# A change to a kernel

A Trainium2 kernel in raw Bass. Each change is traced through the code before it is run; then its result is given, and at the end why.

## The inputs

From the reference program:

~~~python
kernel_name = 'mk_decoder_postln_d1_seqx_r4_81af96'
~~~

The reference program's inputs, by name, type and shape:

~~~text
x: float32 [4, 512, 512]
ctx_2048: float32 [4, 512, 512]
L0_attn_W_K: float32 [16, 128, 512]
L0_attn_W_Q: float32 [16, 128, 512]
L0_attn_W_V: float32 [16, 128, 512]
L0_attn_W_O: float32 [512, 2048]
L0_xattn_gamma: float32 []
L0_ffn_W_g: float32 [2048, 512]
L0_ffn_W_u: float32 [2048, 512]
L0_ffn_W_d: float32 [512, 2048]
~~~

## The kernel

This version passes the check below. Parts that the changes do not touch are left out, as marked.

~~~python
import math
from contextlib import ExitStack
import numpy as np
import concourse.bass as bass
from concourse import mybir
F32 = mybir.dt.float32
F32R = mybir.dt.float32r
BF16 = mybir.dt.bfloat16
ALU = mybir.AluOpType
ACT = mybir.ActivationFunctionType
AX = mybir.AxisListType
P = 128
B, S, D = 4, 512, 512
H, DH = 16, 128
XH, XD = 8, 64
HID = 2048
NT = S // P
NC = D // P
NHT = HID // P
SPLIT = ((0, 0), (0, 1), (1, 0))
# ... lines 21 to 25 left out
class Norm:
    def __init__(self, ctx, nc, name):
        sb = lambda n, shape: ctx.enter_context(nc.sbuf_tensor(f"{name}_{n}", shape, F32))
# ... lines 29 to 32 left out
        sem = lambda n: ctx.enter_context(nc.semaphore(f"{name}_{n}"))
# ... lines 34 to 38 left out
def wait_apart(eng, k, sem, value):
    if not isinstance(value, int):
        if eng.engine not in k.wait_value:
            k.wait_value[eng.engine] = eng.alloc_register("wait_value")
        eng.reg_mov(k.wait_value[eng.engine], value)
        value = k.wait_value[eng.engine]
    eng.wait_ge(k.ready, 1)
    eng.wait_ge(sem, value)
def start_at_one(nc, k, *sems):
    for sem in sems:
        nc.vector.memset(k.unused[:, k.started:k.started + 1], 0.0).then_inc(sem, 1)
        k.started += 1
# ... lines 51 to 54 left out
        last = nc.vector.bn_stats(norm.stats[:, t, :], x)
# ... lines 56 to 58 left out
        last = nc.vector.bn_aggr(norm.mv[:, t, :], norm.stats[:, t, :])
# ... lines 60 to 65 left out
        last = nc.vector.tensor_scalar(outs[t], x, norm.mv[:, t, 0:1], norm.rstd[:, t:t + 1],
                                       ALU.subtract, ALU.mult)
# ... lines 68 to 71 left out
def attention(nc, x_in, wk, wq, wv, wo, wg, wu, wd, acc, wT_ffn, k, norm):
# ... lines 73 to 100 left out
    NPAIR = P * NT * (NT + 1) // 2
    S_BANK = [(0, 0), (0, P), (1, 0), (2, 0)]
    PT_GROUPS = [(0,), (1,), (2, 3)]
    with ExitStack() as ctx:
        sb = lambda n, shape, dt=F32: ctx.enter_context(nc.sbuf_tensor(n, shape, dt))
        sem = lambda n: ctx.enter_context(nc.semaphore(n))
        xT = [sb(f"xT_{p}", [P, NC, B * S], F32R) for p in ("hi", "lo")]
        raw = {n: sb(f"raw_{n}", [P, D]) for n in ("wk", "wq", "wv", "wo")}
        wT = {n: [sb(f"{n}T_{p}", [P, D], F32R) for p in ("hi", "lo")] for n in raw}
        kT = [sb(f"kT_{p}", [P, S], F32R) for p in ("hi", "lo")]
        qT = [sb(f"qT_{p}", [P, S], F32R) for p in ("hi", "lo")]
        vT = sb("vT", [P, S])
        v = [sb(f"v_{p}", [P, S], F32R) for p in ("hi", "lo")]
        probs = sb("probs", [P, NPAIR])
        raw_ffn = sb("raw_ffn", [P, 2, D])
        sign_ffn = sb("sign_ffn", [P, 2, D], BF16)
        pT = [sb(f"pT_{p}", [P, NPAIR], F32R) for p in ("hi", "lo")]
        zT = [sb(f"zT_{p}", [P, S], F32R) for p in ("hi", "lo")]
        low = sb("neg_max", [P, 2, NT])
        total = sb("prob_sum", [P, 2, NT])
        recip = sb("prob_recip", [P, 2, NT])
        banks = [ctx.enter_context(nc.psum_tensor(f"attn_bank{i}", [P, 512], F32)) for i in range(8)]
        proj_bank, score_bank, o_bank, z_bank = banks[0:2], banks[2:5], banks[5:7], banks[7]
# ... lines 124 to 131 left out
        scores_full, logits_ready, exp_done = sem("scores_full"), sem("logits_ready"), sem("exp_done")
        recip_ready = sem("recip_ready")
        pt_full, pt_hi, pt_lo = sem("pt_full"), sem("pt_hi"), sem("pt_lo")
        z_full, z_hi, z_lo = sem("z_full"), sem("z_hi"), sem("z_lo")
# ... lines 136 to 143 left out
        def wait_bank(pe, h, b, name, last):
            i = ORDER[last].index((b, name)) - 2
            if i >= 0:
                pb, pn = ORDER[last][i]
                if pn in WHOLE:
                    pe.wait_ge(proj_hi, full_count(h, pb, pn, last))
                else:
                    pe.wait_ge(proj_lo, lo_count(h, pb, pn, last))
            else:
                pe.wait_ge(proj_lo, h * LO_HEAD + (LO_START + i + 1))
        dest = {"k": kT, "q": qT, "v": v, **wT}
        with nc.Block() as block:
            @block.sync
            def _(sp):
# ... lines 158 to 176 left out
                def next_ffn(h, last):
                    sp.wait_ge(signed, h * 2 + 1)
                    load_d(h)
                    if not last:
                        sp.wait_ge(signed, h * 2 + 2)
                        load_gu(h + 1)
                load_gu(0)
                with sp.Fori(0, H - 2) as h:
                    next_ffn(h, False)
                    sp.wait_ge(proj_full, full_count(h, 2, "wv", False))
                    for n, w in (("wk", wk), ("wq", wq), ("wv", wv)):
                        sp.dma_start(raw[n][:], w[bass.ds(h + 2, 1), :, :].rearrange("o h d -> (o h) d")).then_inc(qkv_loaded, 16)
                    sp.wait_ge(proj_full, full_count(h, B - 1, "wo", False))
                    sp.dma_start(raw["wo"][:].rearrange("p (c f) -> p c f", f=DH),
                                 wo_v[:, :, bass.ds((h + 2) * DH, DH)]).then_inc(wo_loaded, 16)
# ... lines 192 to 198 left out
            def _(pe):
# ... lines 200 to 216 left out
                def scores():
                    for t in range(NT):
                        bank, col = S_BANK[t]
# ... lines 220 to 222 left out
                        if t > 0:
                            last.then_inc(scores_full, 1)
# ... lines 225 to 253 left out
                def step(h, b, last):
                    more = not (last and b == B - 1)
                    nb = (b + 1) % B
# ... lines 257 to 263 left out
                    pe.wait_ge(exp_done, i * NT + NT)
                    for g, js in enumerate(PT_GROUPS):
                        for j in js:
                            for t in range(j, NT):
                                at = pt_at[j] - pt_at[js[0]] + (t - j) * P
                                lt = nc.tensor.transpose(score_bank[g][:, at:at + P],
                                                         probs[:, s_at[t] + j * P:s_at[t] + (j + 1) * P], k.ident[:])
                        lt.then_inc(pt_full, 1)
# ... lines 272 to 279 left out
                    if b < 2:
# ... lines 281 to 283 left out
                        bank = bank_of(b, name, last)[:].bitcast(BF16)
                        for m in range((2, 1)[b]):
                            for c in range(NC):
                                at = (m * NC + c) * P
                                lt = nc.tensor.transpose(bank[:, at:at + P], sign_ffn[:, m, c * P:(c + 1) * P], k.ident16[:])
                        lt.then_inc(proj_full, 1)
# ... lines 290 to 295 left out
                    for j in range(NT):
                        if j < len(PT_GROUPS):
                            pe.wait_ge(pt_lo, i * len(PT_GROUPS) + (j + 1))
# ... lines 299 to 303 left out
                    last_mm.then_inc(z_full, 1)
# ... lines 305 to 328 left out
            def _(act):
                def hi(out, bank, cols, done):
                    nc.scalar.copy(out, bank[:, 0:cols]).then_inc(done, 1)
                def exps(i, par):
                    for t in range(NT):
                        cols = slice(s_at[t], s_at[t] + (t + 1) * P)
                        act.wait_ge(logits_ready, i * NT + (t + 1))
                        nc.scalar.activation(probs[:, cols], probs[:, cols], ACT.Exp, bias=low[:, par, t:t + 1], scale=-1.0,
                                             accum_out=total[:, par, t:t + 1]).then_inc(exp_done, 1)
# ... lines 338 to 349 left out
                def step(h, b, last):
                    more = not (last and b == B - 1)
                    i = h * B + b
                    if b < 2:
                        act.wait_ge(ffn_loaded, h * 48 + (32, 48)[b])
                        if b == 1:
                            act.wait_ge(proj_full, full_count(h, 0, "ffn_gu", last))
                        n = (2, 1)[b]
                        nc.scalar.activation(sign_ffn[:, 0:n, :], raw_ffn[:, 0:n, :], ACT.Sign).then_inc(signed, 1)
                    if more:
                        group(h, b, "k", last)
                        group(h, b, "q", last)
                    for g, js in enumerate(PT_GROUPS):
                        act.wait_ge(pt_full, i * len(PT_GROUPS) + (g + 1))
                        cols = sum(P * (NT - j) for j in js)
                        hi(pT[0][:, pt_at[js[0]]:pt_at[js[0]] + cols], score_bank[g], cols, pt_hi)
                    if more:
                        group(h, b, "vT", last)
                    if b == 2 and not last:
                        for name in ("wk", "wq", "wv"):
                            group(h, b, name, last)
                    if b == 0:
                        act.wait_ge(proj_full, full_count(h, b, "ffn_gu", last))
                        bank = bank_of(b, "ffn_gu", last)[:].bitcast(BF16).rearrange("p (m c f) -> p m c f", m=2, f=P)
                        nc.scalar.copy(gT[:, :, bass.ds(h * P, P)], bank[:, 0, :, :])
                        nc.scalar.copy(uT[:, :, bass.ds(h * P, P)], bank[:, 1, :, :]).then_inc(proj_hi, 1)
                    if b == 1:
                        act.wait_ge(proj_full, full_count(h, b, "ffn_d", last))
                        nc.scalar.copy(dT[:, bass.ds(h * D, D)], bank_of(b, "ffn_d", last)[:].bitcast(BF16)[:, 0:D]).then_inc(proj_hi, 1)
                    act.wait_ge(z_full, i + 1)
                    hi(zT[0][:], z_bank, S, z_hi)
                    if more:
                        exps(i + 1, (b + 1) % 2)
                        group(h, b, "v", last)
                    if b == B - 1 and not last:
                        group(h, b, "wo", last)
                with act.Fori(0, H - 1) as h:
                    for b in range(B):
                        step(h, b, False)
                for b in range(B):
                    step(H - 1, b, True)
            @block.vector
            def _(dve):
                def lo(parts, bank, at, cols, done):
                    nc.vector.tensor_tensor(parts[1][:, at:at + cols], bank[:, 0:cols], parts[0][:, at:at + cols].bitcast(F32),
                                            ALU.subtract).then_inc(done, 1)
                def rows_of_scores(i, par):
                    for t in range(NT):
                        bank, col = S_BANK[t]
                        wait_apart(dve, k, scores_full, i * 3 + (bank + 1))
                        n = (t + 1) * P
                        nc.vector.tensor_tensor_reduce(
                            out=probs[:, s_at[t]:s_at[t] + n], in0=score_bank[bank][:, col:col + n],
                            in1=k.mask[:, S - n:S], scale=-SCALE, scalar=3.0e38, op0=ALU.add, op1=ALU.min,
                            accum_out=low[:, par, t:t + 1]).then_inc(logits_ready, 1)
                start_at_one(nc, k, o_added)
                for t in range(B * NT):
                    dve.wait_ge(xt_hi, t + 1)
                    cols = slice(t * P, (t + 1) * P)
                    nc.vector.tensor_tensor(xT[1][:, :, cols], X_BANK[t % len(X_BANK)][:].rearrange("p (c n) -> p c n", n=P),
                                            xT[0][:, :, cols].bitcast(F32), ALU.subtract).then_inc(xt_lo, 1)
                for n, name in enumerate(START):
                    if name == "v":
                        rows_of_scores(0, 0)
                    if name != "vT":
                        dve.wait_ge(proj_hi, n + 1)
                        lo(dest[name], proj_bank[n % 2], 0, 512, proj_lo)
                def group(h, b, name, last):
                    dve.wait_ge(proj_hi, full_count(h, b, name, last))
                    lo(dest[name], bank_of(b, name, last), 0, 512, proj_lo)
                def step(h, b, last):
                    more = not (last and b == B - 1)
                    i = h * B + b
                    par = b % 2
                    if more:
                        group(h, b, "k", last)
                        group(h, b, "q", last)
                    dve.wait_ge(exp_done, i * NT + NT)
                    nc.vector.reciprocal(recip[:, par, :], total[:, par, :]).then_inc(recip_ready, 1)
                    for g, js in enumerate(PT_GROUPS):
                        dve.wait_ge(pt_hi, i * len(PT_GROUPS) + (g + 1))
                        lo(pT, score_bank[g], pt_at[js[0]], sum(P * (NT - j) for j in js), pt_lo)
                    if b == 2 and not last:
                        for name in ("wk", "wq", "wv"):
                            group(h, b, name, last)
                    dve.wait_ge(z_hi, i + 1)
                    lo(zT, z_bank, 0, S, z_lo)
                    if more:
                        rows_of_scores(i + 1, (b + 1) % 2)
                    dve.wait_ge(recip_ready, i + 1)
                    for t in range(NT):
                        dve.wait_ge(o_full, i * NT + (t + 1))
                        nc.vector.scalar_tensor_tensor(out=acc[:, b * NT + t, :], in0=O_BANK[t][:], scalar=recip[:, par, t:t + 1],
                                                       in1=acc[:, b * NT + t, :], op0=ALU.mult, op1=ALU.add).then_inc(o_added, 1)
                    if more:
                        group(h, b, "v", last)
                    if b == B - 1 and not last:
                        group(h, b, "wo", last)
                    if last:
                        dve.wait_ge(o_added, i * NT + (NT + 1))
                        tiles = [acc[:, b * NT + t, :] for t in range(NT)]
                        norm_stats(nc, dve, k, norm, tiles, LN_EPS, b, first=(b == 0))
                        norm_apply(nc, dve, norm, tiles, tiles, b)
                with dve.Fori(0, H - 1) as h:
                    for b in range(B):
                        step(h, b, False)
                for b in range(B):
# ... lines 457 to 482 stand in the diff
        x_hi, x_lo = sem("xn_hi"), sem("xn_lo")
        vt_full, vt_hi, vt_lo = sem("xvt_full"), sem("xvt_hi"), sem("xvt_lo")
        scores_full, max_ready, exp_done = sem("xscores_full"), sem("xmax_ready"), sem("xexp_done")
# ... lines 486 to 518 stand in the diff
                    nc.gpsimd.tensor_scalar(cp[par][0][:], twice[par][:], 1.0, 1.0, ALU.mult, ALU.mult).then_inc(cp_hi, 1)
# ... lines 520 to 707 stand in the diff
    with ExitStack() as ctx:
        sb = lambda n, shape, dt=F32: ctx.enter_context(nc.sbuf_tensor(n, shape, dt))
        sem = lambda n: ctx.enter_context(nc.semaphore(n))
        wdT = sb("wdT_f32r", [P, NHT * D], F32R)
        xhat = sb("xhat", [P, NT, D])
        scaled = sb("scaled", [P, NT, D])
        xq = sb("xq", [P, NT, D], BF16)
        xqT = sb("xqT", [P, NC, S], BF16)
        amax = sb("amax", [P, NT])
        steps = sb("levels_per_unit", [P, NT])
        step_next = sb("quant_step_next", [P, NT])
        step_now = sb("quant_step_now", [P, NT])
        spread = sb("spread_step", [P, NT, P])
        row_step = sb("row_step", [P, S])
        gate = [sb(f"gate{i}", [P, S]) for i in range(2)]
        silu = [sb(f"silu{i}", [P, S]) for i in range(2)]
        prod = [sb(f"prod{i}", [P, S]) for i in range(2)]
        pT = [[sb(f"prod{i}_{p}", [P, S], F32R) for p in ("hi", "lo")] for i in range(2)]
        g_bank = [ctx.enter_context(nc.psum_tensor(f"g_bank{i}", [P, 512], F32)) for i in range(2)]
        u_bank = [ctx.enter_context(nc.psum_tensor(f"u_bank{i}", [P, 512], F32)) for i in range(2)]
        y_bank = [ctx.enter_context(nc.psum_tensor(f"y_bank{i}", [P, 512], F32)) for i in range(4)]
        amax_ready, steps_a, steps_ready, scaled_ready, spread_ready = (
            sem("amax_ready"), sem("quant_recip"), sem("steps_ready"), sem("scaled_ready"), sem("spread_ready"))
        wd_ready = sem("wd_ready")
        xq_ready, step_kept = sem("xq_ready"), sem("step_kept")
        row_full, row_ready = sem("row_full"), sem("row_ready")
        xqt_full, xqt_ready = sem("xqt_full"), sem("xqt_ready")
        gu_full, gate_ready, silu_ready, prod_ready = sem("gu_full"), sem("gate_ready"), sem("silu_ready"), sem("prod_ready")
        p_hi, p_lo, down_done = sem("p_hi"), sem("p_lo"), sem("down_done")
        y_full, y_added, stored = sem("y_full"), sem("y_added"), sem("stored")
        N2_STATS, N2_APPLY, NQ_STATS, NQ_APPLY, STEPS, SCALED, QUANTISE, SPREAD = 3, 5, 6, 8, 9, 10, 11, 12
        N3_STATS, N3_APPLY = 0, 2
        X_BANKS = (g_bank[0], u_bank[0])
        def tiles_of(b):
            return [acc[:, bass.ds(b * NT + t, 1), :].rearrange("p o d -> p (o d)") for t in range(NT)]
        with nc.Block() as block:
            @block.sync
            def _(sp):
                with sp.Fori(0, B) as b:
                    sp.wait_ge(norm3.done, b + 1)
                    sp.dma_start(out_v[:, bass.ds(b * NT, NT), :], acc[:, bass.ds(b * NT, NT), :]).then_inc(stored, 16)
                sp.wait_ge(stored, 16 * B)
            @block.gpsimd
            def _(pool):
                def split_lo(b, t):
                    i = t % 2
                    pool.wait_ge(p_hi, b * NHT + (t + 1))
                    nc.gpsimd.tensor_tensor(pT[i][1][:], prod[i][:], pT[i][0][:].bitcast(F32), ALU.subtract).then_inc(p_lo, 1)
                norm_gpsimd(nc, pool, norm2, k.minus_half, 0)
                norm_gpsimd(nc, pool, norm_q, k.minus_half, 0)
                def batch(b, first, last):
                    for t in range(NHT):
                        if t == N3_STATS and not first:
                            norm_gpsimd(nc, pool, norm3, k.minus_half, b - 1)
                        split_lo(b, t)
                        if t == N2_STATS - 1 and not last:
                            norm_gpsimd(nc, pool, norm2, k.minus_half, b + 1)
                        if t == NQ_STATS - 1 and not last:
                            norm_gpsimd(nc, pool, norm_q, k.minus_half, b + 1)
                batch(0, True, False)
                with pool.Fori(1, B - 1) as b:
                    batch(b, False, False)
                batch(B - 1, False, True)
                norm_gpsimd(nc, pool, norm3, k.minus_half, B - 1)
            @block.tensor
            def _(pe):
                def turn_x(b, first):
# ... lines 775 to 777 left out
                    for c in range(NC):
                        bank = X_BANKS[c // 2][:].bitcast(BF16)
                        for t in range(NT):
                            at = c % 2 * S + t * P
                            last = nc.tensor.transpose(bank[:, at:at + P], xq[:, t, c * P:(c + 1) * P], k.ident16[:])
# ... lines 783 to 815 left out
                def batch(b, first, last):
                    pe.wait_ge(xqt_ready, b * 2 + 2)
                    pe.wait_ge(row_ready, b + 1)
                    gate_up(b, 0)
                    gate_up(b, 1)
                    for t in range(NHT):
                        if t + 2 < NHT:
                            gate_up(b, t + 2)
                        if t == NHT - 2 and not last:
                            turn_x(b + 1, False)
                        down(b, t, first)
                        if t == NHT - 2 and not last:
                            spread_steps(b + 1)
# ... lines 829 to 833 left out
            def _(act):
                def keep_xqT(b):
                    for c in range(2):
                        act.wait_ge(xqt_full, b * 2 + (c + 1))
                        nc.scalar.copy(xqT[:, 2 * c:2 * c + 2, :],
                                       X_BANKS[c][:].bitcast(BF16).rearrange("p (c n) -> p c n", n=S)).then_inc(xqt_ready, 1)
                def keep_steps(b):
                    act.wait_ge(row_full, b + 1)
                    nc.scalar.copy(row_step[:], g_bank[0][:]).then_inc(row_ready, 1)
                for t in range(NHT):
                    nc.scalar.copy(wdT[:, t * D:(t + 1) * D], dT[:, t * D:(t + 1) * D]).then_inc(wd_ready, 1)
                keep_xqT(0)
                keep_steps(0)
                def hi(b, t):
# ... lines 848 to 851 left out
                    nc.scalar.copy(pT[i][0][:], prod[i][:]).then_inc(p_hi, 1)
                def batch(b, last):
                    for t in range(NHT):
                        i = t % 2
                        act.wait_ge(gate_ready, b * NHT + (t + 1))
                        nc.scalar.activation(silu[i][:], gate[i][:], ACT.Silu).then_inc(silu_ready, 1)
                        if t >= 1:
                            hi(b, t - 1)
                    if not last:
                        keep_xqT(b + 1)
                    hi(b, NHT - 1)
                    if not last:
                        keep_steps(b + 1)
# ... lines 865 to 868 left out
            def _(dve):
# ... lines 870 to 880 left out
                def quant_steps(b, first):
# ... lines 882 to 884 left out
                    nc.vector.tensor_reduce(amax[:], xhat[:], AX.X, ALU.max, apply_absolute_value=True).then_inc(amax_ready, 1)
                    dve.wait_ge(amax_ready, b + 1)
                    nc.vector.tensor_scalar(step_next[:], amax[:], 1.0 / 127.0, None, ALU.mult)
                    nc.vector.reciprocal(steps[:], amax[:]).then_inc(steps_a, 1)
                    dve.wait_ge(steps_a, b + 1)
                    nc.vector.tensor_scalar(steps[:], steps[:], 127.0, None, ALU.mult).then_inc(steps_ready, 1)
# ... lines 891 to 924 left out
                def product(b, t):
# ... lines 926 to 929 left out
                    nc.vector.tensor_tensor(prod[i][:], u_bank[i][:], silu[i][:], ALU.mult).then_inc(prod_ready, 1)
                def batch(b, first, last):
# ... lines 932 to 936 left out
                    for t in range(NHT):
                        i = t % 2
                        dve.wait_ge(gu_full, b * NHT + (t + 1))
                        nc.vector.tensor_tensor(gate[i][:], g_bank[i][:], row_step[:], ALU.mult).then_inc(gate_ready, 1)
# ... lines 941 to 967 left out
                    for t in range(NT):
                        dve.wait_ge(y_full, b * NT + (t + 1))
                        nc.vector.scalar_tensor_tensor(out=tiles[t], in0=y_bank[t][:], scalar=step_now[:, t:t + 1],
                                                       in1=tiles[t], op0=ALU.mult, op1=ALU.add).then_inc(y_added, 1)
# ... lines 972 to 977 left out
class Constants:
    def __init__(self, ctx, nc):
        sb = lambda n, shape, dt=F32: ctx.enter_context(nc.sbuf_tensor(n, shape, dt))
        self.ident = sb("ident", [P, P])
# ... lines 982 to 1004 left out
def decoder_layer(nc, x, context, wk, wq, wv, wo, gamma, wg, wu, wd, out):
    with ExitStack() as ctx:
        acc = ctx.enter_context(nc.sbuf_tensor("acc", [P, B * NT, D], F32))
# ... lines 1008 to 1033 left out
~~~

## The check

Each version is built for the chip and then run in the instruction-level simulator with its race detector on. The run must end, and the outputs must be finite and agree with the reference within bounds. A version can fail by a data race, a semaphore race, a deadlock, NaN or inf, wrong values, a read of memory that it has not written, or a refusal by the build. The simulator fills memory that was never written with NaN and refuses most reads of bytes that still belong to an earlier tile. The race detector takes semaphore waits and drains, with what follows from them, as order. Queue order serves between TensorE's matmuls and transposes, except in the row-tile case below; on another engine it does not order a compute instruction's write after an earlier compute instruction's read, whatever the distance. It also counts as data races, when nothing orders them, two engines on one PSUM bank and 32-partition quadrant, reads included; two matmuls from different row tiles of one tiling mode into one bank and quadrant; and two Pool instructions in which different Q7 cores both read or both write the same 16 partitions, the cores being counted from each operand's start partition. A wait on an engine's compute instruction covers its earlier compute instructions. Most reads of SBUF or PSUM bytes last written under another tensor's name are refused, padding included.

## Change 1, to the kernel above

~~~diff
--- before.py
+++ after.py
@@ -457,26 +457,29 @@
                     step(H - 1, b, True)
                 dve.wait_ge(norm.done, B)
 def cross_attention(nc, ctx_in, gamma_in, acc, k):
+    S_AHEAD, PT_AHEAD = 10, 2
     ctx_v = ctx_in.rearrange("b (t p) d -> p (b t) d", p=P)
     XSCALE = 1.0 / math.sqrt(XD)
+    ITEMS, UNITS = B * XH, B * XH * NT
+    PAIRS = XH // 2
     with ExitStack() as ctx:
         sb = lambda n, shape, dt=F32: ctx.enter_context(nc.sbuf_tensor(n, shape, dt))
         sem = lambda n: ctx.enter_context(nc.semaphore(n))
         gamma = sb("gamma", [P, 1])
-        nat = sb("ctx_rows", [P, NT, D])
+        nat = sb("ctx_rows", [P, PAIRS, D])
         twice = [sb(f"ctx_twice{i}", [P, D]) for i in range(2)]
-        val = [sb(f"val_{p}", [P, NT, NT, 4, XD], F32R) for p in ("hi", "lo")]
+        val = [sb(f"val_{p}", [P, NT, PAIRS, 4, XD], F32R) for p in ("hi", "lo")]
         xs = [sb(f"xs{i}", [P, D], F32R) for i in range(2)]
         cp = [[sb(f"cp{i}_{p}", [P, D], F32R) for p in ("hi", "lo")] for i in range(2)]
-        probs = [sb(f"xprobs{i}", [P, NT, S]) for i in range(2)]
+        probs = [sb(f"xprobs{i}", [P, NT, S]) for i in range(4)]
         pT = [sb(f"xpT_{p}", [P, NT, S], F32R) for p in ("hi", "lo")]
-        negmax = sb("xneg_max", [P, 2, NT])
-        total = sb("xprob_sum", [P, 2, NT])
-        recip = sb("xprob_recip", [P, 2, NT])
-        banks = [ctx.enter_context(nc.psum_tensor(f"x_bank{i}", [P, 512], F32)) for i in range(7)]
-        pt_bank, score_bank, z_bank = banks[0:4], banks[4:6], banks[6]
+        negmax = sb("xneg_max", [P, 4, NT])
+        total = sb("xprob_sum", [P, 4, NT])
+        recip = sb("xprob_recip", [P, 4, NT])
+        banks = [ctx.enter_context(nc.psum_tensor(f"x_bank{i}", [P, 512], F32)) for i in range(8)]
+        pt_bank, score_bank, z_bank = banks[0:4], banks[4:6], banks[6:8]
         gamma_loaded = sem("gamma_loaded")
-        nat_loaded = sem("ctx_loaded")
+        nat_loaded = [sem(f"ctx_loaded{p}") for p in range(PAIRS)]
         twice_loaded = [sem(f"ctx_twice_loaded{i}") for i in range(2)]
         zeroed = sem("x_zeroed")
         cp_hi, cp_ready = sem("cp_hi"), sem("cp_ready")
@@ -486,33 +489,67 @@
         recip_ready, probs_ready = sem("xrecip_ready"), sem("xprobs_ready")
         pt_full, pt_hi, pt_lo = sem("xpt_full"), sem("xpt_hi"), sem("xpt_lo")
         z_full, z_added = sem("xz_full"), sem("xz_added")
+        def ahead(b, h, d):
+            return b + (h + d) // XH, (h + d) % XH
+        def exists(n, limit):
+            return not isinstance(n, int) or 0 <= n < limit
+        def wait_count(eng, sem, value):
+            if not isinstance(value, int) or value > 0:
+                eng.wait_ge(sem, value)
+        def values_follow(b, h):
+            return h % 2 == 1 and exists(b + 1, B)
+        def s_slot(u):
+            return u + u // (2 * NT)
+        def v_slot(pair):
+            return s_slot(2 * NT * pair + 2 * NT - 1) + 1
+        assert s_slot(XH * NT) % 2 == 0
+        def batches(eng, step):
+            for h in range(XH):
+                step(-1, h)
+            with eng.Fori(0, B - 1) as b:
+                for h in range(XH):
+                    step(b, h)
+            for h in range(XH):
+                step(B - 1, h)
         with nc.Block() as block:
             @block.sync
             def _(sp):
-                sp.dma_start(gamma[:], gamma_in[None, :].to_broadcast([P, 1])).then_inc(gamma_loaded, 16)
                 def load_twice(b, h):
                     for half in range(2):
                         sp.dma_start(twice[h % 2][half * XD:(half + 1) * XD, :],
                                      ctx_in[bass.ds(b, 1), h * XD:(h + 1) * XD, :].rearrange("o r d -> (o r) d")).then_inc(twice_loaded[h % 2], 16)
+                def load_values(b, pair):
+                    sp.dma_start(nat[:, pair, :], ctx_v[:, bass.ds(b * NT + pair, 1), :].rearrange("p o d -> p (o d)")).then_inc(nat_loaded[pair], 16)
                 load_twice(0, 0)
-                sp.dma_start(nat[:], ctx_v[:, 0:NT, :]).then_inc(nat_loaded, 16)
+                for pair in range(2):
+                    load_values(0, pair)
                 load_twice(0, 1)
-                def batch(b, last):
+                for pair in range(2, PAIRS):
+                    load_values(0, pair)
+                sp.dma_start(gamma[:], gamma_in[None, :].to_broadcast([P, 1])).then_inc(gamma_loaded, 16)
+                for pair in range(PAIRS):
+                    sp.wait_ge(vt_full, pair + 1)
+                    load_values(1, pair)
+                def step(b, h):
+                    m = b * XH + h
+                    nb, nh = ahead(b, h, 6)
+                    if exists(m + 6, ITEMS) and exists(m + 4, ITEMS):
+                        wait_count(sp, cp_ready, m + 5)
+                        load_twice(nb, nh)
+                    if h % 2 == 1 and not isinstance(b, int):
+                        sp.wait_ge(vt_full, (b + 1) * PAIRS + (h // 2 + 1))
+                        load_values(b + 2, h // 2)
+                for h in range(XH):
+                    step(-1, h)
+                with sp.Fori(0, B - 2) as b:
                     for h in range(XH):
-                        if not (last and h + 2 >= XH):
-                            sp.wait_ge(cp_ready, b * XH + (h + 1))
-                            load_twice(b if h + 2 < XH else b + 1, (h + 2) % XH)
-                        if h == 0 and not last:
-                            sp.wait_ge(vt_full, b * NT + NT)
-                            sp.dma_start(nat[:], ctx_v[:, bass.ds((b + 1) * NT, NT), :]).then_inc(nat_loaded, 16)
-                with sp.Fori(0, B - 1) as b:
-                    batch(b, False)
-                batch(B - 1, True)
+                        step(b, h)
+                for h in range(XH):
+                    step(B - 2, h)
+                for h in range(XH):
+                    step(B - 1, h)
             @block.gpsimd
             def _(pool):
-                for p in range(2):
-                    last = nc.gpsimd.memset(val[p][:].bitcast(F32), 0.0)
-                last.then_inc(zeroed, 1)
                 def split_context(b, h):
                     par = h % 2
                     wait_apart(pool, k, twice_loaded[par], b * (16 * XH) + 32 * (h // 2 + 1))
@@ -520,188 +557,176 @@
                     pool.wait_ge(cp_hi, b * XH + (h + 1))
                     nc.gpsimd.tensor_tensor(cp[par][1][:], twice[par][:], cp[par][0][:].bitcast(F32),
                                             ALU.subtract).then_inc(cp_ready, 1)
-                def normalise(m, par):
-                    wait_apart(pool, k, recip_ready, m + 1)
-                    for t in range(NT):
-                        nc.gpsimd.tensor_scalar(probs[par][:, t, :], probs[par][:, t, :], recip[:, par, t:t + 1], 1.0,
-                                                ALU.mult, ALU.mult).then_inc(probs_ready, 1)
-                split_context(0, 0)
-                split_context(0, 1)
-                normalise(0, 0)
-                pool.wait_ge(scores_full, NT)
-                split_context(0, 2)
-                def step(b, h, last):
+                def step(b, h):
                     m = b * XH + h
-                    if not (last and h == XH - 1):
-                        normalise(m + 1, (h + 1) % 2)
-                    if not (last and h + 3 >= XH):
-                        wait_apart(pool, k, scores_full, m * NT + 2 * NT)
-                        split_context(b if h + 3 < XH else b + 1, (h + 3) % XH)
-                with pool.Fori(0, B - 1) as b:
-                    for h in range(XH):
-                        step(b, h, False)
-                for h in range(XH):
-                    step(B - 1, h, True)
+                    if exists(m + 4, ITEMS):
+                        if exists(m + 2, ITEMS):
+                            wait_apart(pool, k, scores_full, m * NT + 3 * NT)
+                        split_context(*ahead(b, h, 4))
+                    if exists(m + 2, ITEMS):
+                        wait_apart(pool, k, recip_ready, m + 3)
+                        q = (h + 2) % 4
+                        for t in range(NT):
+                            nc.gpsimd.tensor_scalar(probs[q][:, t, :], probs[q][:, t, :], recip[:, q, t:t + 1], 1.0,
+                                                    ALU.mult, ALU.mult).then_inc(probs_ready, 1)
+                batches(pool, step)
             @block.tensor
             def _(pe):
-                def transpose_values(b):
-                    pe.wait_ge(nat_loaded, b * 16 + 16)
+                def transpose_values(b, h, u):
+                    pair = h // 2
+                    bank = score_bank[v_slot(pair) % 2]
+                    pe.wait_ge(nat_loaded[pair], b * 16 + 32)
+                    wait_count(pe, exp_done, u + S_AHEAD)
                     for j in range(NT):
-                        for t in range(NT):
-                            last = nc.tensor.transpose(pt_bank[j][:, t * P:(t + 1) * P], nat[:, t, j * P:(j + 1) * P], k.ident[:])
-                        last.then_inc(vt_full, 1)
-                def scores_tile(m, h, t):
+                        last = nc.tensor.transpose(bank[:, j * P:(j + 1) * P], nat[:, pair, j * P:(j + 1) * P], k.ident[:])
+                    last.then_inc(vt_full, 1)
+                def scores_tile(b, h, j, v):
+                    u = h * NT + j
+                    wait_bank(b, u, v)
+                    nb, nh = ahead(b, h, (j + S_AHEAD) // NT)
+                    t = (j + S_AHEAD) % NT
+                    if t == 0:
+                        pe.wait_ge(cp_ready, nb * XH + (nh + 1))
+                        pe.wait_ge(x_lo, nb * XH + (nh + 1))
                     for p in range(2):
-                        last = nc.tensor.matmul(score_bank[t % 2][:], xs[h % 2][:, t * P:(t + 1) * P], cp[h % 2][p][:],
+                        last = nc.tensor.matmul(score_bank[s_slot(u) % 2][:], xs[nh % 2][:, t * P:(t + 1) * P], cp[nh % 2][p][:],
                                                 start=(p == 0), stop=(p == 1))
                     last.then_inc(scores_full, 1)
-                pe.wait_ge(zeroed, 1)
-                transpose_values(0)
-                for h in range(2):
-                    pe.wait_ge(x_lo, h + 1)
-                    pe.wait_ge(cp_ready, h + 1)
-                    for t in range(NT):
-                        if h * NT + t >= 2:
-                            pe.wait_ge(exp_done, h * NT + t - 1)
-                        scores_tile(h, h, t)
-                def step(b, h, last):
+                def wait_bank(b, u, v):
+                    if isinstance(v, int) and v < 2:
+                        pe.wait_ge(vt_lo, v + 1)
+                    elif u % (2 * NT) == 0:
+                        pe.wait_ge(exp_done, v)
+                    elif u % (2 * NT) == 1:
+                        if isinstance(b, int) and b == B - 1 and u > 1:
+                            pe.wait_ge(exp_done, v - 2)
+                        else:
+                            pe.wait_ge(vt_lo, (b + 1) * PAIRS + u // (2 * NT))
+                    else:
+                        pe.wait_ge(exp_done, v - 1)
+                def step(b, h):
                     m = b * XH + h
                     par, pair = h % 2, h // 2
-                    if h == 0:
-                        pe.wait_ge(vt_lo, b * NT + NT)
-                    pe.wait_ge(probs_ready, m * NT + NT)
                     for j in range(NT):
-                        for t in range(NT):
-                            lt = nc.tensor.transpose(pt_bank[j][:, t * P:(t + 1) * P], probs[par][:, t, j * P:(j + 1) * P], k.ident[:])
-                        lt.then_inc(pt_full, 1)
-                    more = not (last and h + 2 >= XH)
-                    if more:
-                        pe.wait_ge(cp_ready, m + 3)
-                        pe.wait_ge(x_lo, m + 3)
-                    for j in range(NT):
-                        if more:
-                            pe.wait_ge(exp_done, m * NT + (NT + j + 3))
-                            scores_tile(m + 2, h + 2, j)
-                        if j == 0 and par == 0:
-                            pe.wait_ge(z_added, b * (XH // 2) + (pair + 1))
-                        pe.wait_ge(pt_lo, m * NT + (j + 1))
-                        for n, (vp, pp) in enumerate(SPLIT):
-                            lt = nc.tensor.matmul(z_bank[:], val[vp][:, j, pair, 2 * par:2 * par + 2, :].rearrange("p a d -> p (a d)"),
-                                                  pT[pp][:, j, :], start=(par == 0 and j == 0 and n == 0),
-                                                  stop=(par == 1 and j == NT - 1 and n == 2))
-                    if par == 1:
-                        lt.then_inc(z_full, 1)
-                    if h == XH - 1 and not last:
-                        transpose_values(b + 1)
+                        u = m * NT + j
+                        if exists(u + PT_AHEAD, UNITS):
+                            nh = ahead(b, h, (j + PT_AHEAD) // NT)[1]
+                            jt = (j + PT_AHEAD) % NT
+                            if jt == 0:
+                                pe.wait_ge(probs_ready, u + PT_AHEAD + NT)
+                            wait_count(pe, pt_lo, u + PT_AHEAD - NT + 1)
+                            for t in range(NT):
+                                lt = nc.tensor.transpose(pt_bank[jt][:, t * P:(t + 1) * P],
+                                                         probs[nh % 4][:, t, jt * P:(jt + 1) * P], k.ident[:])
+                            lt.then_inc(pt_full, 1)
+                        if exists(u + S_AHEAD, UNITS):
+                            scores_tile(b, h, j, u + S_AHEAD)
+                        if exists(u, UNITS):
+                            if j == 0 and par == 0:
+                                pe.wait_ge(z_added, b * PAIRS + (pair + 1))
+                                pe.wait_ge(vt_lo, b * PAIRS + (pair + 1))
+                            pe.wait_ge(pt_lo, u + 1)
+                            for n, (vp, pp) in enumerate(SPLIT):
+                                lt = nc.tensor.matmul(z_bank[pair % 2][:], val[vp][:, j, pair, 2 * par:2 * par + 2, :].rearrange("p a d -> p (a d)"),
+                                                      pT[pp][:, j, :], start=(par == 0 and j == 0 and n == 0),
+                                                      stop=(par == 1 and j == NT - 1 and n == 2))
+                            if par == 1 and j == NT - 1:
+                                lt.then_inc(z_full, 1)
+                        if j == NT - 1 and values_follow(b, h):
+                            transpose_values(b, h, u)
+                for h in range(XH):
+                    step(-1, h)
+                pe.wait_ge(zeroed, 1)
                 with pe.Fori(0, B - 1) as b:
                     for h in range(XH):
-                        step(b, h, False)
+                        step(b, h)
                 for h in range(XH):
-                    step(B - 1, h, True)
-            def quarters(x, j):
-                return x[:, j, :, 0:4:3, :]
+                    step(B - 1, h)
+            def values_of(x, pair):
+                return x[:, :, pair, 0:4:3, :]
+            def transposed(pair):
+                return score_bank[v_slot(pair) % 2][:].rearrange("p (a c d) -> p a c d", a=NT, c=2)
             @block.scalar
             def _(act):
-                def values_hi(b):
+                def step(b, h):
+                    m = b * XH + h
                     for j in range(NT):
-                        act.wait_ge(vt_full, b * NT + (j + 1))
-                        nc.scalar.copy(quarters(val[0], j), pt_bank[j][:].rearrange("p (a c d) -> p a c d", a=NT, c=2)).then_inc(vt_hi, 1)
-                def x_split_hi(b, h):
-                    rows = slice(h % 2 * XD, (h % 2 + 1) * XD)
-                    nc.scalar.activation(xs[h % 2][rows, :], acc[rows, bass.ds(b * NT + h // 2, 1), :].rearrange("p o d -> p (o d)"),
-                                         ACT.Copy, scale=XSCALE).then_inc(x_hi, 1)
-                def exp_tile(m, par, t):
-                    act.wait_ge(max_ready, m * NT + (t + 1))
-                    nc.scalar.activation(probs[par][:, t, :], score_bank[t % 2][:], ACT.Exp, bias=negmax[:, par, t:t + 1],
-                                         accum_out=total[:, par, t:t + 1]).then_inc(exp_done, 1)
-                x_split_hi(0, 0)
-                x_split_hi(0, 1)
-                act.wait_ge(zeroed, 1)
-                values_hi(0)
-                for h in range(2):
-                    for t in range(NT):
-                        exp_tile(h, h, t)
-                    if h == 0:
-                        x_split_hi(0, 2)
-                def step(b, h, last):
-                    m = b * XH + h
-                    par = h % 2
-                    more = not (last and h + 2 >= XH)
-                    for j in range(NT):
-                        act.wait_ge(pt_full, m * NT + (j + 1))
-                        nc.scalar.copy(pT[0][:, j, :], pt_bank[j][:]).then_inc(pt_hi, 1)
-                        if j >= 1 and more:
-                            exp_tile(m + 2, par, j - 1)
-                    if more:
-                        exp_tile(m + 2, par, NT - 1)
-                    if not (last and h + 3 >= XH):
-                        act.wait_ge(scores_full, m * NT + 2 * NT)
-                        x_split_hi(b if h + 3 < XH else b + 1, (h + 3) % XH)
-                    if h == XH - 1 and not last:
-                        values_hi(b + 1)
-                with act.Fori(0, B - 1) as b:
-                    for h in range(XH):
-                        step(b, h, False)
-                for h in range(XH):
-                    step(B - 1, h, True)
+                        u = m * NT + j
+                        if exists(u + S_AHEAD - 1, UNITS):
+                            v = u + S_AHEAD - 1
+                            q = (h + (j + S_AHEAD - 1) // NT) % 4
+                            t = (j + S_AHEAD - 1) % NT
+                            slot = s_slot((h * NT + j - 1) % (XH * NT))
+                            act.wait_ge(max_ready, v + 1)
+                            nc.scalar.activation(probs[q][:, t, :], score_bank[slot % 2][:], ACT.Exp, bias=negmax[:, q, t:t + 1],
+                                                 accum_out=total[:, q, t:t + 1]).then_inc(exp_done, 1)
+                        if exists(u + PT_AHEAD, UNITS):
+                            jt = (j + PT_AHEAD) % NT
+                            act.wait_ge(pt_full, u + PT_AHEAD + 1)
+                            nc.scalar.copy(pT[0][:, jt, :], pt_bank[jt][:]).then_inc(pt_hi, 1)
+                        if j == 2 and exists(m + 4, ITEMS):
+                            nb, nh = ahead(b, h, 4)
+                            rows = slice(nh % 2 * XD, (nh % 2 + 1) * XD)
+                            if exists(m + 2, ITEMS):
+                                act.wait_ge(scores_full, m * NT + 3 * NT)
+                            nc.scalar.activation(xs[nh % 2][rows, :], acc[rows, bass.ds(nb * NT + nh // 2, 1), :].rearrange("p o d -> p (o d)"),
+                                                 ACT.Copy, scale=XSCALE).then_inc(x_hi, 1)
+                    if values_follow(b, h):
+                        pair = h // 2
+                        act.wait_ge(vt_full, (b + 1) * PAIRS + (pair + 1))
+                        nc.scalar.copy(values_of(val[0], pair), transposed(pair)).then_inc(vt_hi, 1)
+                batches(act, step)
             @block.vector
             def _(dve):
-                def values_lo(b):
-                    for j in range(NT):
-                        dve.wait_ge(vt_hi, b * NT + (j + 1))
-                        nc.vector.tensor_tensor(quarters(val[1], j), pt_bank[j][:].rearrange("p (a c d) -> p a c d", a=NT, c=2),
-                                                quarters(val[0], j).bitcast(F32), ALU.subtract).then_inc(vt_lo, 1)
-                def x_split_lo(b, h):
-                    rows = slice(h % 2 * XD, (h % 2 + 1) * XD)
-                    other = slice((1 - h % 2) * XD, (2 - h % 2) * XD)
-                    dve.wait_ge(x_hi, b * XH + (h + 1))
-                    nc.vector.scalar_tensor_tensor(out=xs[h % 2][other, :], in0=acc[rows, bass.ds(b * NT + h // 2, 1), :].rearrange("p o d -> p (o d)"),
-                                                   scalar=XSCALE, in1=xs[h % 2][rows, :].bitcast(F32),
-                                                   op0=ALU.mult, op1=ALU.subtract).then_inc(x_lo, 1)
-                def max_tile(m, par, t):
-                    dve.wait_ge(scores_full, m * NT + (t + 1))
-                    nc.vector.tensor_reduce(negmax[:, par, t:t + 1], score_bank[t % 2][:], AX.X, ALU.max, negate=True).then_inc(max_ready, 1)
-                def reciprocals(m, par):
-                    dve.wait_ge(exp_done, m * NT + NT)
-                    nc.vector.reciprocal(recip[:, par, :], total[:, par, :]).then_inc(recip_ready, 1)
-                start_at_one(nc, k, z_added)
-                dve.wait_ge(gamma_loaded, 16)
-                x_split_lo(0, 0)
-                x_split_lo(0, 1)
-                dve.wait_ge(zeroed, 1)
-                values_lo(0)
-                for t in range(NT):
-                    max_tile(0, 0, t)
-                reciprocals(0, 0)
-                for t in range(NT):
-                    max_tile(1, 1, t)
-                x_split_lo(0, 2)
-                def step(b, h, last):
+                for p in range(2):
+                    last = nc.vector.memset(val[p][:, :, :, 1:3, :].bitcast(F32), 0.0)
+                last.then_inc(zeroed, 1)
+                start_at_one(nc, k, z_added, z_added)
+                def step(b, h):
                     m = b * XH + h
                     par, pair = h % 2, h // 2
-                    more = not (last and h + 2 >= XH)
-                    if not (last and h == XH - 1):
-                        reciprocals(m + 1, 1 - par)
                     for j in range(NT):
-                        dve.wait_ge(pt_hi, m * NT + (j + 1))
-                        nc.vector.tensor_tensor(pT[1][:, j, :], pt_bank[j][:], pT[0][:, j, :].bitcast(F32), ALU.subtract).then_inc(pt_lo, 1)
-                        if more:
-                            max_tile(m + 2, par, j)
-                    if not (last and h + 3 >= XH):
-                        x_split_lo(b if h + 3 < XH else b + 1, (h + 3) % XH)
-                    if par == 1:
-                        dve.wait_ge(z_full, b * (XH // 2) + (pair + 1))
+                        u = m * NT + j
+                        if j == NT - 1 and exists(m + 2, ITEMS):
+                            q = (h + 2) % 4
+                            dve.wait_ge(exp_done, m * NT + 3 * NT)
+                            nc.vector.reciprocal(recip[:, q, :], total[:, q, :]).then_inc(recip_ready, 1)
+                        if exists(u + S_AHEAD, UNITS):
+                            q = (h + (j + S_AHEAD) // NT) % 4
+                            t = (j + S_AHEAD) % NT
+                            dve.wait_ge(scores_full, u + S_AHEAD + 1)
+                            nc.vector.tensor_reduce(negmax[:, q, t:t + 1], score_bank[s_slot(h * NT + j) % 2][:], AX.X, ALU.max,
+                                                    negate=True).then_inc(max_ready, 1)
+                        if exists(u + PT_AHEAD, UNITS):
+                            jt = (j + PT_AHEAD) % NT
+                            dve.wait_ge(pt_hi, u + PT_AHEAD + 1)
+                            nc.vector.tensor_tensor(pT[1][:, jt, :], pt_bank[jt][:], pT[0][:, jt, :].bitcast(F32), ALU.subtract).then_inc(pt_lo, 1)
+                        if j == 2 and exists(m + 4, ITEMS):
+                            nb, nh = ahead(b, h, 4)
+                            rows = slice(nh % 2 * XD, (nh % 2 + 1) * XD)
+                            other = slice((1 - nh % 2) * XD, (2 - nh % 2) * XD)
+                            dve.wait_ge(x_hi, nb * XH + (nh + 1))
+                            nc.vector.scalar_tensor_tensor(out=xs[nh % 2][other, :], in0=acc[rows, bass.ds(nb * NT + nh // 2, 1), :].rearrange("p o d -> p (o d)"),
+                                                           scalar=XSCALE, in1=xs[nh % 2][rows, :].bitcast(F32),
+                                                           op0=ALU.mult, op1=ALU.subtract).then_inc(x_lo, 1)
+                    if par == 1 and exists(m, ITEMS):
+                        dve.wait_ge(z_full, b * PAIRS + (pair + 1))
                         tile = acc[:, bass.ds(b * NT + pair, 1), :].rearrange("p o d -> p (o d)")
-                        nc.vector.scalar_tensor_tensor(out=tile, in0=z_bank[:], scalar=gamma[:, 0:1], in1=tile,
+                        nc.vector.scalar_tensor_tensor(out=tile, in0=z_bank[pair % 2][:], scalar=gamma[:, 0:1], in1=tile,
                                                        op0=ALU.mult, op1=ALU.add).then_inc(z_added, 1)
-                    if h == XH - 1 and not last:
-                        values_lo(b + 1)
+                    if values_follow(b, h):
+                        dve.wait_ge(vt_hi, (b + 1) * PAIRS + (pair + 1))
+                        nc.vector.tensor_tensor(values_of(val[1], pair), transposed(pair), values_of(val[0], pair).bitcast(F32),
+                                                ALU.subtract).then_inc(vt_lo, 1)
+                for h in range(XH):
+                    step(-1, h)
+                dve.wait_ge(gamma_loaded, 16)
                 with dve.Fori(0, B - 1) as b:
                     for h in range(XH):
-                        step(b, h, False)
+                        step(b, h)
                 for h in range(XH):
-                    step(B - 1, h, True)
-                dve.wait_ge(z_added, B * XH // 2 + 1)
+                    step(B - 1, h)
+                dve.wait_ge(z_added, B * PAIRS + 2)
 def ffn(nc, acc, wT, out, k, norm2, norm_q, norm3):
     out_v = out.rearrange("b (t p) d -> p (b t) d", p=P)
     gT, uT, dT = wT
~~~

### Trace

1. The diff, hunk by hunk.
- Head of `cross_attention`: adds `S_AHEAD, PT_AHEAD = 10, 2`, ITEMS = 32, UNITS = 128, PAIRS = 4.
- Buffers: `probs` goes from 2 to 4 buffers; `negmax`, `total`, `recip` go from 2 to 4 columns of NT. PSUM goes from 7 to 8 banks, with `z_bank` now two. `nat_loaded` becomes four semaphores.
- Helpers: `ahead`, `exists`, `wait_count`, `values_follow`, `s_slot`, `v_slot`, `batches`.
- Sync queue: loads of `twice`, `nat` and `gamma` are reordered, with new waits on `vt_full`.
- Pool: the memset moves away; `split_context` of item m+4 and normalising of item m+2 are in one step.
- Tensor: one unit pipeline, with scores 10 units ahead, transposes 2 ahead, and context transposes in the score banks.
- Scalar and Vector: the same unit pipeline; Vector zeroes only slots 1:3 of `val`; `z_added` starts at 2.

2. Space. `probs` grows by 2 × 4·512·4 B = 16 KiB. The visible tensors of this phase: nat 8, twice 4, val 32, xs 4, cp 8, probs 32, pT 16 = 104 KiB, and `acc` is 32 KiB. The FFN weights and constants have left-out declarations, so a full total cannot be formed. PSUM has 8 banks of 2 KiB, which is the whole 16 KiB; attention and ffn also allocate eight.

3. Do the score banks alternate properly once the context transposes share them? `s_slot(u) = u + u // 8` on the local unit u. Score v=0 is issued at b=-1, h=5, j=2: local u=22, slot 24, bank 0. v=1 has slot 25, bank 1. Values of pair 2 take `v_slot(2)` = 26, bank 0; v=2 is slot 27, bank 1; v=3 is slot 28, bank 0. Pairs 0 and 1 take slots 8 (bank 0) and 17 (bank 1).
- v=0 and v=1 wait `vt_lo` ≥ 1 and 2, matching pairs 0 and 1.
- Pair 2 waits `exp_done` ≥ u+10 = -9+10 = 1, which frees bank 0 from v=0.
- v=2 waits `exp_done` ≥ 2; v=3 waits `vt_lo` ≥ 0·4+24//8 = 3; v=4 waits `exp_done` ≥ 3.
- Middle trip, b=0, u=9: `vt_lo` ≥ 4+1 = 5, the first pair of batch 1. Last batch, u=9: no values, slot 10, prior user u=6 = v-3, wait `exp_done` ≥ v-2.
Each bank is released by the line that names its previous reader.

4. Do Scalar and Vector agree on the bank? Vector uses `s_slot(h*NT + j)` for v=u+10; Scalar uses `s_slot((h * NT + j - 1) % (XH * NT))` for v=u+9. At h=0, j=0 the latter gives s_slot(31)=34, bank 0, the slot at which Tensor issued that unit. They agree.

5. Is `probs[q]` rewritten too soon? Item i's first exp follows `max_ready`, which follows `scores_full` of v=4i, issued at u=4i-10. By then the transposes up to unit 4i-8 have been issued on Tensor, past item i-4's last unit 4i-13. A wait on a Tensor instruction covers its earlier ones, so the reuse is ordered; `total` and `recip` follow through `probs_ready`.

6. Are the `val` bytes safe? Vector zeroes slots 1:3; copies fill 0 and 3 (`0:4:3`), so the sets are disjoint. Tensor waits `zeroed` before batch 0. Values of batch b+1 for a pair are written after `vt_full`, which comes after that pair's last matmul at j=3 of odd h. The next use waits `vt_lo` ≥ b·4+pair+1. `z_added`: group g waits g+1 with 2 at the start, so group g-2 is done; the final wait of 18 = 16+2 matches. The width of `k.unused` for the extra start column is in left-out lines.

7. Does the sync queue's prologue feed what it waits for? In program order it issues `load_twice(0, 0)`, values 0 and 1, `load_twice(0, 1)`, values 2 and 3, gamma. Then:
`for pair in range(PAIRS): sp.wait_ge(vt_full, pair + 1); load_values(1, pair)`.
Only after this loop does `step(-1, h)` run, and its first load is at m=-4: `load_twice` of item 2 after `cp_ready` ≥ 1. So item 2's `twice` bytes are requested only after `vt_full` has reached 4.

8. When does `vt_full` reach 4? It rises once per pair, in `transpose_values`, at odd h with j == 3. For b=-1: pair 0 at h=1, pair 1 at h=3, pair 2 at h=5, pair 3 at h=7, j=3, which is u=-1. Before that on the same queue come the scores of u=-10 to -1, that is v=0 to v=9.

9. What does v=8 need? It is issued at b=-1, h=7, j=2: u=-2, v=8. `ahead(-1, 7, 12 // 4)` gives (0, 2), and t = 12 % 4 = 0. So `pe.wait_ge(cp_ready, nb * XH + (nh + 1))` waits for `cp_ready` ≥ 3.

10. Who raises `cp_ready` to 3? Pool at m=-2 (h=6): `split_context(0, 2)`, which waits `twice_loaded[0]` ≥ 0 + 32·(2//2+1) = 64. The prologue loaded parity 0 once, two halves of 16 = 32. The other 32 come from sync's step m=-4, behind the `vt_full` ≥ 4 wait. Items 0 and 1 give `cp_ready` = 2 only.

11. Could the cycle open another way? Items 0 and 1 supply v=0 to v=7, at u=-10 to -3; their x splits and exps proceed. Pairs 0, 1 and 2 are transposed, so sync passes `vt_full` ≥ 1, 2, 3 and then blocks on 4. Tensor blocks at v=8 on `cp_ready` ≥ 3. Pool blocks on `twice_loaded[0]` ≥ 64. No other queue loads `twice` or increments `vt_full`, and all counts are immediate, so no schedule escapes: sync → Tensor → Pool → sync.

12. Remaining places. The in-loop `load_values(b + 2, ...)` waits `vt_full` ≥ (b+1)·4+h//2+1, consistent with reuse of `nat`. The `twice` waits in steps are consistent as well (item m+6 after `cp_ready` m+5). Neither is reached.

13. Weighing. Bank reuse, `probs` and `val` close on explicit waits. The prologue's fourth `vt_full` wait stands ahead of the load that Tensor needs to get there, on every schedule. The unseen width of `k.unused` and total space are lesser doubts that could be met at build. The forecast is a deadlock in the prologue of cross attention, before any of its z matmuls.

Verdict before the run: it deadlocks (chance of passing: 3 in 100).

### Result

The version deadlocked.

~~~text
DeadlockException: Deadlock detected!
simulate(): machine quiescent with 28 timeline(s) still parked — deadlock:
  core 0 I-2289: parked on SemWait { wait: SyncWait { sync_type: semaphore, id: 160, ant_name: Some("xvt_full"), wait_mode: sem_ge_imm, wait_value: Some(4), wait_reg: None }, receive_overhead_ns: 0 }
  core 0 I-2477: parked on SemWait { wait: SyncWait { sync_type: semaphore, id: 153, ant_name: Some("ctx_twice_loaded0"), wait_mode: sem_ge_imm, wait_value: Some(64), wait_reg: None }, receive_overhead_ns: 35 }
  core 0 I-2823: parked on SemWait { wait: SyncWait { sync_type: semaphore, id: 167, ant_name: Some("xprobs_ready"), wait_mode: sem_ge_imm, wait_value: Some(4), wait_reg: None }, receive_overhead_ns: 29 }
  core 0 I-3917: parked on SemWait { wait: SyncWait { sync_type: semaphore, id: 168, ant_name: Some("xpt_full"), wait_mode: sem_ge_imm, wait_value: Some(1), wait_reg: None }, receive_overhead_ns: 8 }
[cut]
~~~

## Trying a fix

Steps 7 to 10 found this: `xvt_full` ≥ 4 is the sync loop's fourth wait, and `ctx_twice_loaded0` ≥ 64 is Pool's wait for item 2, whose load stands behind that loop. The batch 1 loads must interleave with the `twice` loads, inside `step(-1, h)`. The message is cut.

~~~diff
--- before.py
+++ after.py
@@ -528,7 +528,4 @@
                     load_values(0, pair)
                 sp.dma_start(gamma[:], gamma_in[None, :].to_broadcast([P, 1])).then_inc(gamma_loaded, 16)
-                for pair in range(PAIRS):
-                    sp.wait_ge(vt_full, pair + 1)
-                    load_values(1, pair)
                 def step(b, h):
                     m = b * XH + h
@@ -537,5 +534,5 @@
                         wait_count(sp, cp_ready, m + 5)
                         load_twice(nb, nh)
-                    if h % 2 == 1 and not isinstance(b, int):
+                    if h % 2 == 1 and exists(b + 2, B):
                         sp.wait_ge(vt_full, (b + 1) * PAIRS + (h // 2 + 1))
                         load_values(b + 2, h // 2)
~~~

With `b = -1` the step waits for `vt_full` ≥ 1 to 4 and loads batch 1. Items 2 and 3 are requested at h = 4 and 5, before the waits for 3 and 4, so v=8 gets its `cp_ready`. `exists(b + 2, B)` stops loads past batch 3. Every later count closes on paper. The risk is a race that the deadlock hid, such as around `z_added` starting at 2, or the unseen width of `k.unused`. Chance of passing: 86 in 100.

The patched version stopped with an error in the simulator.

~~~text
ValueError: sem-ge-reg wait on semaphore #170 (xpt_lo) compares with register PE_tmp_2855 = -1, which the hardware reads as unsigned 4294967295. A wait value must be between 0 and 2147483647.
~~~

### A second try, on top of the first

The first deadlock is gone, and a fault that it hid shows. `wait_count(pe, pt_lo, u + PT_AHEAD - NT + 1)` asks for u - 1. `wait_count` drops non-positive values only when they are integers. In `pe.Fori(0, B - 1)` the value is a register: b=0, h=0, j=0 gives 0 + 2 - 4 + 1 = -1, the message's number on `xpt_lo`; j=1 gives 0, also a wait that nothing should need. The repair must keep the release of `pt_bank[jt]` from unit u-2, without values below 0. That wait already exists: step u-2 executes `pe.wait_ge(pt_lo, u + 1)` with its own u, so u - 1 here, earlier on the same queue. Units before 0 never used the bank. The added wait is therefore dropped. The other printed register waits are positive at b=0.

~~~diff
--- before.py
+++ after.py
@@ -612,5 +612,4 @@
                             if jt == 0:
                                 pe.wait_ge(probs_ready, u + PT_AHEAD + NT)
-                            wait_count(pe, pt_lo, u + PT_AHEAD - NT + 1)
                             for t in range(NT):
                                 lt = nc.tensor.transpose(pt_bank[jt][:, t * P:(t + 1) * P],
~~~

Each dropped wait with a positive value has an equal one two units earlier on Tensor, and step u-1 waits for one count more, so bank order is unchanged across loop trips and in the last batch. No negative register value remains in the printed waits. The new order adds no wait, so no new deadlock. What may remain is a race or wrong value in the steady loop, which neither run has reached, or a fault resting on left-out lines. Chance of passing: 87 in 100.

The patched version passed the check.

The pass confirms both edits together and nothing about a chip, where the patched version was not run. Both faults are cured; no overlap or part of the change is given up.

The batch 1 loads need not "interleave with the `twice` loads": placing them after the `step(-1, h)` calls also breaks the cycle. "Every later count closes on paper" missed the -1. The loop "which neither run has reached" had been entered by Tensor in the second run.

## Why change 1 failed

A queue cannot pass its own unmet wait; the code gives this. Before the change, sync's `batch` requested item 2 with `load_twice` ahead of its first `vt_full` wait.

The second rule is the run's: a register wait value must not be negative, and `wait_count` filters integers only. The old loop waited for `m * NT + (j + 1)`, never below 1.

A chip would be harmed by the first fault: the waits are the same, and the Trainium skill's page on debugging hangs names unsatisfiable semaphore waits as a cause of hangs (not run). The second would harm it too by the message's account: the hardware reads -1 as 4294967295, a count that `xpt_lo` never reaches.

The trace in hindsight. The forecast was right, by steps 7, 8 and 10.

Step 11 is false in "Tensor blocks at v=8 on `cp_ready` ≥ 3": at u=-2 the transposes precede `scores_tile`, so the `probs_ready` ≥ 4 wait is met first, as the message shows. The `cp_ready` wait of step 9 stands behind it and is equally unmet, so the cycle is unchanged.

Step 3 writes "24//8 = 3" for v=3; the local unit is 25, and 25//8 is still 3.

The trace never worked out the `pt_lo` value of the transposes at the first trip of the loop, which the deadlock hid until the second run.

The result settles the build doubts of steps 2 and 6 (total space, width of `k.unused`), which rested on left-out lines: the kernel was built and simulated, and the patched version, with the same tensors, passed.

To carry over. When prefetches are hoisted into a queue's prologue behind waits, check for each wait whether its last increment needs a load that the same queue issues only later. Follow the waiting engines' program order to the first unmet wait. Where a count is offset backwards, also work it out at the first trip of the loop, where a register can turn negative.
